# A change to a kernel

A Trainium2 kernel in Tile for eight cores. Each change is traced through the code before it is run; then its result is given, and at the end why.

## The inputs

From the reference program:

~~~python
kernel_name = 'mk_seq_postln_d1_jaxref_r8_fe7d10'
~~~

The reference program's inputs, by name, type and shape, before any split over the cores:

~~~text
L0_attn_x: bfloat16 [2, 1024, 128]
L0_attn_W_in: bfloat16 [128, 512]
L0_attn_conv_w: bfloat16 [256, 1, 4]
L0_attn_conv_b: bfloat16 [256]
L0_attn_W_x: bfloat16 [256, 32]
L0_attn_W_dt: bfloat16 [256, 256]
L0_attn_b_dt: bfloat16 [256]
L0_attn_A_log: bfloat16 [16]
L0_attn_D: bfloat16 [256]
L0_attn_W_out: bfloat16 [256, 128]
L0_ffn_w_g: bfloat16 [128, 8]
L0_ffn_c_fc: bfloat16 [8, 128, 512]
L0_ffn_c_proj: bfloat16 [8, 512, 128]
~~~

## The kernel

This version passes the check below.

~~~python
import contextlib
import concourse.bass as bass
import concourse.tile as tile
from concourse import mybir
A = mybir.AluOpType
F = mybir.ActivationFunctionType
ET = mybir.EngineType
AX = mybir.AxisListType
bf = mybir.dt.bfloat16
f32 = mybir.dt.float32
u32 = mybir.dt.uint32
G8 = [list(range(8))]
NQ = 2
T = 1024 // NQ
H = T // 2
CAP = 640.0
LN_EPS = 1e-5
POOL_B = {0: (2, 5), 1: (1, 3, 5)}
def input_shard_spec():
    return {
        "L0_attn_x": ("core_a", None, None),
        "L0_attn_W_dt": (None, ("core_b", "hbm")),
        "L0_attn_b_dt": (("core_b", "hbm"),),
    }
def kernel(tc, ins, outs):
    nc = tc.nc
    v, s, pl, pe, sp = nc.vector, nc.scalar, nc.gpsimd, nc.tensor, nc.sync
    x, W_in, conv_w, conv_b = (ins["L0_attn_" + k] for k in ("x", "W_in", "conv_w", "conv_b"))
    W_x, W_dt, b_dt, A_log = (ins["L0_attn_" + k] for k in ("W_x", "W_dt", "b_dt", "A_log"))
    Dp, W_out = ins["L0_attn_D"], ins["L0_attn_W_out"]
    w_g, c_fc, c_proj = ins["L0_ffn_w_g"], ins["L0_ffn_c_fc"], ins["L0_ffn_c_proj"]
    out = outs[0]
    with (
        tc.sbuf_pool(name="c", bufs=1) as c,
        tc.sbuf_pool(name="w", bufs=2) as w,
        tc.psum_pool(name="ps", bufs=1) as ps_,
    ):
        def P(tag, shape, dt_=f32, name=None):
            return ps_.tile(shape, dt_, tag=tag, name=name or tag, bufs={"r": 3, "m": 1, "y": 1, "e": 2, "f": 1}[tag])
        wu = c.tile([128, 256], bf, name="wu")
        v.memset(wu[:], 0.0)
        xt = [c.tile([128, 4, 128], bf, name=f"xt{q}") for q in range(NQ)]
        cwb = c.tile([128, 2, 128, 4], bf, name="cwb")
        Wi = c.tile([128, 256], bf, name="Wi")
        sp.dma_start(out=xt[0][:], in_=x[0, 0:T, :].rearrange("(p j) d -> p j d", j=4))
        cwf = conv_w[:].rearrange("c o k -> o (c k)")
        for m in range(2):
            s.dma_start(out=cwb[:, m].rearrange("p c k -> p (c k)"), in_=cwf[:, 512 * m:512 * m + 512].to_broadcast([128, 512]))
        sp.dma_start(out=Wi[:], in_=W_in[:, 0:256])
        sp.dma_start(out=xt[1][:], in_=x[0, T:2 * T, :].rearrange("(p j) d -> p j d", j=4))
        s.preload_act_table_set("silu_and_others")
        cb = c.tile([128, 2], bf, name="cb")
        s.dma_start(out=cb[:], in_=conv_b[:].rearrange("(m p) -> p m", p=128))
        Wd = c.tile([128, 2, 64], bf, name="Wd")
        sp.dma_start(out=Wd[:], in_=W_dt[:].rearrange("(m p) n -> p m n", p=128))
        Wx = c.tile([128, 2, 32], bf, name="Wx")
        sp.dma_start(out=Wx[:], in_=W_x[:].rearrange("(m p) n -> p m n", p=128))
        bd = c.tile([128, 1], bf, name="bd")
        for h in range(2):
            sp.dma_start(out=bd[64 * h:64 * h + 64, :], in_=b_dt[:].unsqueeze(1))
        Al = c.tile([16, 1], bf, name="Al")
        sp.dma_start(out=Al[:], in_=A_log[:].unsqueeze(1))
        Dt = c.tile([128, 2], bf, name="Dt")
        sp.dma_start(out=Dt[:], in_=Dp[:].rearrange("(m p) -> p m", p=128))
        Wf = c.tile([128, 8, 512], bf, name="Wf")
        sp.dma_start(out=Wf[:], in_=c_fc[:].rearrange("e p h -> p e h"))
        Wo = c.tile([128, 4, 128], bf, name="Wo")
        wg = c.tile([128, 8], bf, name="wg")
        Wp = c.tile([128, 8, 4, 128], bf, name="Wp")
        xow = [c.tile([128, 128], bf, name=f"xow{q}") for q in range(NQ)]
        def late_loads():
            sp.dma_start(out=Wp[:], in_=c_proj[:].rearrange("e (p k) d -> p e k d", k=4))
            for h in range(2):
                sp.dma_start(out=Wo[64 * h:64 * h + 64], in_=W_out[:].rearrange("(g p) d -> p g d", p=64))
        pid_v = v.partition_id()
        pid_p = pl.partition_id()
        g_v = v.snap(pid_v % 4)
        b4_v = v.snap((pid_v // 4) * 4)
        g_p = pl.snap(pid_p % 4)
        ones = c.tile([128, 512], bf, name="ones")
        pl.memset(ones[:], 1.0)
        E = c.tile([128, 384], bf, name="E")
        pl.affine_select(E[:], ones[:, 0:384], [[-1, 384]], A.is_equal, 0.0, base=128, channel_multiplier=1)
        ident = E[:, 128:256]
        rep = c.tile([128, 2, 8, 8, 16], bf, name="rep")
        R16 = c.tile([16, 8, 16], bf, name="R16")
        bs = c.tile([128, 8, 64], bf, name="bs")
        bs0 = c.tile([128, 8, 64], bf, name="bs0")
        T3 = c.tile([128, 4, 128], bf, name="T3")
        M8 = c.tile([128, 8, 128], bf, name="M8")
        FB = c.tile([128, 128], bf, name="FB")
        io8 = c.tile([128, 8], u32, name="io8")
        nhalf = c.tile([128, 1], f32, name="nhalf")
        hf = c.tile([128, 1], f32, name="hf")
        ygz = [c.tile([128, 8, 64], bf, name=f"yg{q}") for q in range(NQ)]
        Wk = c.tile([128, 4, 256], bf, name="Wk")
        WBC = c.tile([128, 2, 2, 8, 16], bf, name="WBC")
        sel = c.tile([128, 2, 64], bf, name="sel")
        selD = c.tile([128, 2, 64], bf, name="selD")
        wz = c.tile([128, 64], bf, name="wz")
        Ap = c.tile([128, 1], f32, name="Ap")
        bdf = c.tile([128, 1], f32, name="bdf")
        nbd = c.tile([128, 1], f32, name="nbd")
        c30 = c.tile([128, 1], f32, name="c30")
        eps = c.tile([128, 1], f32, name="eps")
        Apos = c.tile([128, 1], f32, name="Apos")
        xT = c.tile([128, 3 + 1024], bf, name="xT")
        xc = [c.tile([128, 2, T], bf, name=f"xc{q}") for q in range(NQ)]
        zs = [c.tile([128, H], bf, name=f"zs{q}") for q in range(NQ)]
        Br = [c.tile([128, T], bf, name=f"Br{q}") for q in range(NQ)]
        Cr = [c.tile([128, T], bf, name=f"Cr{q}") for q in range(NQ)]
        dt = [c.tile([128, H], bf, name=f"dt{q}") for q in range(NQ)]
        du = [c.tile([128, H], bf, name=f"du{q}") for q in range(NQ)]
        us = [c.tile([128, 8, 2, H], bf, name=f"us{q}") for q in range(NQ)]
        def warm(n, tag="e", N=256):
            d = P(tag, [128, 512], name="warm")
            for _ in range(n):
                pe.matmul(d[:, 0:N], wu[:, 0:128], wu[:, 0:N], start=True, stop=True)
        def conv_weights(m):
            v.tensor_tensor(Wk[:, :, 128 * m:128 * m + 128].rearrange("p k c -> p c k"), cwb[:, m],
                            Wi[:, 128 * m:128 * m + 128].unsqueeze(2).to_broadcast([128, 128, 4]), A.mult)
        def transpose_x(q):
            tp = P("fy"[q], [128, T], bf, name="tp")
            for j in range(4):
                pe.transpose(tp[:, 128 * j:128 * j + 128], xt[q][:, j, :], ident)
            dst = xT[:, 3 + q * T:3 + (q + 1) * T].rearrange("d (p j) -> d j p", j=4)
            src = tp[:].rearrange("d (j p) -> d j p", j=4)
            if q == 0:
                s.activation(dst, src, F.Copy)
            else:
                v.tensor_copy(dst, src)
        def conv(q):
            for m in range(2):
                ps = P("r", [128, T], name="xcp")
                for k in range(4):
                    pe.matmul(ps[:], Wk[:, k, 128 * m:128 * m + 128], xT[:, q * T + k:q * T + k + T], start=k == 0, stop=k == 3)
                s.activation(xc[q][:, m, :], ps[:], F.Silu, bias=cb[:, m:m + 1])
        def conv0():
            for m in range(2):
                for c0, c1 in ((0, H), (H, T)):
                    ps = P("r", [128, T], name="xcp")
                    for k in range(4):
                        pe.matmul(ps[:, c0:c1], Wk[:, k, 128 * m:128 * m + 128], xT[:, k + c0:k + c1], start=k == 0, stop=k == 3)
                    s.activation(xc[0][:, m, c0:c1], ps[:, c0:c1], F.Silu, bias=cb[:, m:m + 1])
        def zgate(q):
            ps = P("fm"[q], [128, H], name="zp")
            for h in range(2):
                pe.matmul(ps[64 * h:64 * h + 64, :], wz[:], xT[:, 3 + q * T + h * H:3 + q * T + (h + 1) * H], start=True, stop=True)
            s.activation(zs[q][:], ps[:], F.Silu)
        dtp, up, ex, eL = {}, {}, {}, {}
        def delta_mm(q):
            dtp[q] = P("e", [128, H], name="dtp")
            up[q] = P("e", [128, H], name="up")
            for m in range(2):
                for h in range(2):
                    pe.matmul(dtp[q][64 * h:64 * h + 64, :], Wd[:, m, :], xc[q][:, m, h * H:(h + 1) * H], start=m == 0, stop=m == 1)
            xm = w.tile([128, H], f32, tag="xm", name="xm")
            ex[q] = w.tile([128, H], f32, tag="ex", name="ex")
            if q == 0:
                v.tensor_scalar(xm[:], dtp[q][:], bdf[:], 30.0, A.add, A.min)
                s.activation(ex[q][:], xm[:], F.Exp)
            else:
                s.activation(xm[:], dtp[q][:], F.Relu, bias=nbd[:], scale=-1.0)
                s.activation(ex[q][:], xm[:], F.Exp, bias=c30[:], scale=-1.0)
        def up_mm(q):
            for m in range(2):
                for h in range(2):
                    pe.matmul(up[q][64 * h:64 * h + 64, :], sel[:, m, :], xc[q][:, m, h * H:(h + 1) * H], start=m == 0, stop=m == 1)
        def delta_ln(q):
            eL[q] = w.tile([128, H], f32, tag="L", name="L")
            s.activation(eL[q][:], ex[q][:], F.Ln, bias=1.0)
        def delta_dt(q):
            v.scalar_tensor_tensor(dt[q][:], dtp[q][:], bdf[:], eL[q][:], A.add, A.max)
        def delta_du(q):
            v.tensor_tensor(du[q][:], up[q][:], dt[q][:], A.mult)
        def u_dma(q, js):
            for j in js:
                for h in range(2):
                    k = 64 * h + 8 * j
                    sp.dma_start(out=us[q][:, j, h, :], in_=du[q][k:k + 8, :].unsqueeze(1).to_broadcast([8, 16, H]))
        def bc(q, a):
            dst = (Br, Cr)[a][q]
            ps = P("fm"[a], [128, T], name="bcp")
            for m in range(2):
                pe.matmul(ps[:], WBC[:, m, a].rearrange("p c n -> p (c n)"), xc[q][:, m, :], start=m == 0, stop=m == 1)
            s.activation(dst[:], ps[:], F.Copy)
        at, bt, ht, hct = {}, {}, {}, {}
        yps = {}
        def rep_mm(src, j):
            ps = P("r", [128, T], name="rp")
            for h in range(2):
                pe.matmul(ps[:, h * H:(h + 1) * H], rep[:, h, j].rearrange("k c n -> k (c n)"), src[:], start=True, stop=True)
            return ps
        def rep_a(q, j):
            act_a(q, j, rep_mm(dt[q], j))
        def act_a(q, j, ps):
            at[q, j] = w.tile([128, T], f32, tag="a", name="a", bufs=12)
            s.activation(at[q, j][:], ps[:], F.Exp, scale=Ap[:])
        def rep_u(q, j):
            ps = rep_mm(du[q], j)
            s.activation(us[q][:, j].rearrange("p h t -> p (h t)"), ps[:], F.Copy)
        def emit_b(q, j, src=None):
            t = w.tile([128, T], bf, tag="b", name="b", bufs=8)
            if src is None:
                src = us[q][:, j].rearrange("p h t -> p (h t)")
            (pl if j in POOL_B[q] else v).tensor_tensor(t[:], src, Br[q][:], A.mult)
            bt[q, j] = t
        def emit_scan(q, j):
            t = w.tile([128, T], bf, tag="h", name="hh", bufs=10)
            init = 0.0 if q == 0 else ht[q - 1, j][:, T - 1:T]
            v.tensor_tensor_scan(t[:], at[q, j][:], bt[q, j][:], init, A.mult, A.add)
            ht[q, j] = t
        def emit_hc(q, j, eng=None):
            t = w.tile([128, T], bf, tag="hc", name="hc", bufs=8)
            (eng or pl).tensor_tensor(t[:], ht[q, j][:], Cr[q][:], A.mult)
            hct[q, j] = t
        def emit_y(q, j):
            if j == 0:
                yps[q] = P("y", [128, H], name="y")
                for m in range(2):
                    for h in range(2):
                        pe.matmul(yps[q][64 * h:64 * h + 64, :], selD[:, m, :], xc[q][:, m, h * H:(h + 1) * H], start=m == 0, stop=False)
            for h in range(2):
                pe.matmul(yps[q][64 * h:64 * h + 64, :], bs[:, j, :], hct[q, j][:, h * H:(h + 1) * H], start=False, stop=j == 7)
        ya = [c.tile([128, 8, 64], bf, name=f"ya{q}") for q in range(NQ)]
        ca = [c.tile([128, 8, 16], bf, name=f"ca{q}") for q in range(NQ)]
        oa = [c.tile([128, 8, 128], bf, name=f"oa{q}") for q in range(NQ)]
        X = {}
        def gate_y(q):
            v.tensor_tensor(ygz[q][:, bass.ds(b4_v, 4), :], yps[q][:].rearrange("p (t s) -> p s t", s=4),
                            zs[q][:].rearrange("p (t s) -> p s t", s=4), A.mult)
        def exchange_y(q):
            n = X["cc"].remote_dma_broadcast_einops(ya[q][:], ygz[q][:], remote_sem=X["cc"].sems[q], rearrange="R p S f -> S p R f")
            X["cc"].wait_inc(X["cc"].sems[q], n, acquire=[ya[q][:]])
        def ln_stats(src):
            st = w.tile([128, 6], f32, tag="st", name="st")
            v.bn_stats(st[:], src)
            mv = w.tile([128, 2], f32, tag="mv", name="mv")
            v.bn_aggr(mv[:], st[:])
            rs = w.tile([128, 1], f32, tag="rs", name="rs")
            ve = w.tile([128, 1], f32, tag="ve", name="ve")
            v.tensor_scalar(ve[:], mv[:, 1:2], LN_EPS, None, A.add)
            pl.tensor_tensor(rs[:], ve[:], nhalf[:], A.pow)
            return mv, rs
        def ln_stats_act(q, src):
            st = w.tile([128, 6], f32, tag="st", name="st")
            v.bn_stats(st[:], src)
            mv = w.tile([128, 2], f32, tag="mv", name="mv")
            v.bn_aggr(mv[:], st[:])
            rs = w.tile([128, 1], f32, tag="rs", name="rs")
            if q == 0:
                lv = w.tile([128, 1], f32, tag="lv", name="lv")
                s.activation(lv[:], mv[:, 1:2], F.Ln, bias=eps[:])
                s.activation(rs[:], lv[:], F.Exp, scale=-0.5)
            else:
                s.activation(rs[:], mv[:, 1:2], F.Abs_reciprocal_sqrt, bias=eps[:])
            return mv, rs
        xb = [c.tile([128, 128], bf, name=f"xb{q}") for q in range(NQ)]
        oh = [c.tile([128, 2, 8], bf, name=f"oh{q}") for q in range(NQ)]
        ohp = c.tile([128, NQ, 2, 8], f32, name="ohp")
        pw = [c.tile([128, 2], f32, name=f"pw{q}") for q in range(NQ)]
        xT1 = [c.tile([128, 128], bf, name=f"xT1_{q}") for q in range(NQ)]
        tk, nms = {}, {}
        nmean = c.tile([128, 1], f32, name="nmean")
        def tokens_r(q):
            tk[q] = P("m", [128, 128], name="po")
            pe.matmul(tk[q][:], ident, xow[q][:], start=True, stop=False)
        def tokens_a(q):
            po = tk[q]
            for r in range(8):
                for h in range(2):
                    hs = slice(64 * h, 64 * h + 64)
                    pe.matmul(po[hs, :], ya[q][hs, r, :], Wo[hs, r % 4, :], start=False, stop=r == 7)
            if q == 0:
                rp7 = rep_mm(dt[1], 7)
                emit_scan(1, 2)
            tk[q] = (po,) + ln_stats_act(q, po[:])
            if q == 0:
                nms["rp7"] = rp7
                emit_b(1, 6)
                v.tensor_scalar(nmean[:], tk[q][1][:, 0:1], -1.0, None, A.mult)
        def tokens_b(q):
            sx, mv, rs = tk[q]
            if q == NQ - 1:
                v.tensor_scalar(xb[q][:], sx[:], mv[:, 0:1], rs[:], A.subtract, A.mult)
            else:
                nm = w.tile([128, 1], f32, tag="nm", name="nm")
                s.activation(nm[:], nmean[:], F.Copy, scale=rs[:])
                s.activation(xb[q][:], sx[:], F.Identity, bias=nm[:], scale=rs[:])
                act_a(1, 7, nms["rp7"])
            tp = P("y" if q == NQ - 1 else "f", [128, 128], bf, name="tp1")
            pe.transpose(tp[:], xb[q][:], ident)
            tk[q] = tp
        def tokens_c(q):
            if q == NQ - 1:
                v.tensor_copy(xT1[q][:], tk[q][:])
            else:
                s.activation(xT1[q][:], tk[q][:], F.Copy)
        gt = {}
        def gate_l(q):
            lp = gt[q] = P("m", [128, 8], name="lp")
            pe.matmul(lp[:], xT1[q][:], wg[:], start=True, stop=True)
        def gate_max(q):
            tv = gt[q, "v"] = w.tile([128, 8], f32, tag="tv", name="tv")
            v.max(tv[:], gt[q][:])
        def gate_ix(q):
            tv = gt[q, "v"]
            ti = gt[q, "i"] = w.tile([128, 8], u32, tag="ti", name="ti")
            v.max_index(ti[:], tv[:], gt[q][:])
            d = w.tile([128, 1], f32, tag="d", name="d")
            v.tensor_tensor(d[:], tv[:, 0:1], tv[:, 1:2], A.subtract)
            tk[q] = d
        def gate_oh(q):
            v.tensor_tensor(oh[q][:], io8[:].unsqueeze(1).to_broadcast([128, 2, 8]),
                            gt[q, "i"][:, 0:2].unsqueeze(2).to_broadcast([128, 2, 8]), A.is_equal)
        def gate_t(q):
            t = w.tile([128, 1], f32, tag="t", name="t")
            s.activation(t[:], tk[q][:], F.Tanh, scale=0.5)
            tk[q] = t
        def gate_b(q):
            if q == 0:
                for k in range(2):
                    s.activation(pw[q][:, k:k + 1], tk[q][:], F.Identity, bias=hf[:], scale=0.5 - k)
                for k in range(2):
                    s.activation(ohp[:, q, k, :], oh[q][:, k, :], F.Copy, scale=pw[q][:, k:k + 1])
                return
            for k in range(2):
                v.tensor_scalar(pw[q][:, k:k + 1], tk[q][:], 0.5 - k, 0.5, A.mult, A.add)
            v.tensor_tensor(ohp[:, q], oh[q][:], pw[q][:].unsqueeze(2).to_broadcast([128, 2, 8]), A.mult)
        def ffn(q, tags, sizes, after):
            ggs = {}
            eo = {}
            def fc(e):
                ps = P("m" if (q, e) == (1, 3) else "r", [128, 4, 128], name="fp")
                for k in range(4):
                    pe.matmul(ps[:, k, :], Wf[:, e].rearrange("d (p k) -> d k p", k=4)[:, k, :], xT1[q][:], start=True, stop=True)
                ggs[e] = w.tile([128, 4, 128], bf, tag="gg", name="gg", bufs=5)
                s.activation(ggs[e][:], ps[:], F.Gelu)
            first = [sum(sizes[:i]) for i in range(len(sizes))]
            def proj(e):
                i = max(i for i in range(len(sizes)) if first[i] <= e)
                if e == first[i]:
                    eo[i] = P(tags[i], [128, sizes[i], 128], name="eo")
                for k in range(4):
                    pe.matmul(eo[i][:, e - first[i], :], ggs[e][:, k, :], Wp[:, e, k, :], start=k == 0, stop=k == 3)
            after(-1, eo)
            ahead = 3 + q
            for e in range(ahead):
                fc(e)
                if e == 1:
                    after(-0.7, eo)
            after(-0.5, eo)
            for e in range(8):
                if e + ahead < 8:
                    fc(e + ahead)
                proj(e)
                after(e, eo)
            return eo
        def exchange_oh(q):
            n = X["cc"].remote_dma_broadcast_einops(ca[q][:], oh[q][:].rearrange("p k e -> p (k e)"),
                                                    remote_sem=X["cc"].sems[2 + q], repeat="R p f -> S p R f")
            X["cc"].wait_inc(X["cc"].sems[2 + q], n, acquire=[ca[q][:]])
        cnt = {}
        csum = c.tile([128, 2, 16], bf, name="csum")
        def count(q2):
            if q2 == 0:
                cnt["b"] = P("f", [128, NQ, 2, 8], name="base")
            base = cnt["b"]
            first = q2 == 0
            def add(o, m, src, stop=False):
                nonlocal first
                pe.matmul(o, m, src, start=first, stop=stop)
                first = False
            def flat(q):
                return base[:, q].rearrange("p k e -> p (k e)")
            all_ = ones[:, 0:128]
            for r in range(8):
                add(flat(q2), M8[:, r, :], ca[q2][:, r, :])
            if q2 == 1:
                add(flat(0), FB[:], csum[:, 0, :])
                for g in range(2):
                    add(base[:, :, 1, :], all_, csum[:, g, 0:8].unsqueeze(1).to_broadcast([128, NQ, 8]), stop=g == 1)
            else:
                for r in range(8):
                    add(flat(1), all_ if r < 4 else FB[:], ca[q2][:, r, :])
                for r in range(8):
                    add(base[:, :, 1, :], all_, ca[q2][:, r, 0:8].unsqueeze(1).to_broadcast([128, NQ, 8]))
            return base
        def weights():
            base = count(1)
            kw = w.tile([128, 2, 8], f32, tag="kw", name="kw")
            v.scalar_tensor_tensor(kw[:], base[:, 1], CAP, ohp[:, 1], A.is_lt, A.mult)
            k0 = w.tile([128, 2, 8], f32, tag="k0", name="k0")
            v.scalar_tensor_tensor(k0[:], base[:, 0], CAP, oh[0][:], A.is_lt, A.mult)
            keep = w.tile([128, 2], f32, tag="keep", name="keep")
            v.tensor_reduce(keep[:], k0[:], AX.X, A.add)
            wq = w.tile([128, 8], f32, tag="wq", name="wq")
            v.tensor_tensor(wq[:], kw[:, 0, :], kw[:, 1, :], A.add)
            return wq, keep
        S0 = {}
        so0 = c.tile([128, 128], f32, name="so0")
        def choices0(k, e0, n):
            if e0 == 0:
                S0["mk", k] = c.tile([128, 8, 128], bf, name=f"mk{k}")
            v.tensor_tensor(S0["mk", k][:, e0:e0 + n, :], eo0[e0 // 4][:, e0 % 4:e0 % 4 + n, :],
                            ohp[:, 0, k, e0:e0 + n].unsqueeze(2).to_broadcast([128, n, 128]), A.mult)
        def choices_mm(k, hf):
            if (k, hf) == (0, 0):
                S0["s"] = P("e", [128, 2, 128], name="S0")
            S0[k] = S0["s"][:, k, :]
            for e in range(4 * hf, 4 * hf + 4):
                pe.matmul(S0[k], ident, S0["mk", k][:, e, :], start=k + e == 0, stop=k == 1 and e == 7)
        def finish(q, so_, mv, rs):
            ob = c.tile([128, 128], bf, name=f"ob{q}")
            (pl, v)[q].tensor_scalar(ob[:], so_[:], mv[:, 0:1], rs[:], A.subtract, A.mult)
            dst = out[:, q * T:(q + 1) * T, :].rearrange("b (p g) d -> p b (g d)", g=4)
            n = X["cc"].remote_dma_broadcast_einops(oa[q][:], ob[:], remote_sem=X["cc"].sems[4 + q], repeat="R p f -> S p R f")
            X["cc"].wait_inc(X["cc"].sems[4 + q], n, acquire=[oa[q][:]])
            sp.dma_start(out=dst, in_=oa[q][:].rearrange("p (b g) d -> p b (g d)", b=2))
        with tc.manual_schedule(engines={ET.Activation, ET.PE, ET.DVE, ET.Pool, ET.SP}):
            v.memset(xT[:, 0:3], 0.0)
            v.memset(c30[:], 30.0)
            v.memset(eps[:], LN_EPS)
            warm(9)
            transpose_x(0)
            warm(3)
            for m in range(2):
                conv_weights(m)
            v.tensor_copy(R16[:], ident[0:16, 0:16].unsqueeze(1).to_broadcast([16, 8, 16]))
            for m in range(2):
                v.tensor_copy(sel[:, m, :], E[:, bass.ds(g_v * 64 + (128 - 128 * m), 64)])
            for m in range(2):
                v.tensor_copy(WBC[:, m], Wx[:, m, :].rearrange("p (a n) -> p a n", a=2).unsqueeze(2).to_broadcast([128, 2, 8, 16]))
            v.tensor_copy(bdf[:], bd[:])
            v.tensor_scalar(nbd[:], bd[:], -1.0, 30.0, A.mult, A.add)
            conv0()
            transpose_x(1)
            for h in range(2):
                r = slice(64 * h, 64 * h + 64)
                pl.tensor_copy(rep[r, h].rearrange("k j c n -> k (j c) n"),
                               ident[r, 64 * h:64 * h + 64].unsqueeze(2).to_broadcast([64, 64, 16]))
                pl.memset(rep[r, 1 - h], 0.0)
            pl.affine_select(bs0[:], ones[:].rearrange("p (j k) -> p j k", j=8), [[128, 8], [-16, 64]], A.is_ge, 0.0,
                             base=0, channel_multiplier=1)
            pl.affine_select(bs[:], bs0[:], [[-128, 8], [16, 64]], A.is_ge, 0.0, base=15, channel_multiplier=-1)
            pl.iota(io8[:], [[1, 8]], base=0, channel_multiplier=0)
            for q in range(NQ):
                pl.tensor_copy(xow[q][:], xt[q][:, bass.ds(g_p, 1), :].rearrange("p o d -> p (o d)"))
            pl.memset(T3[:, 0, :], 0.0)
            for k, op in ((1, A.is_gt), (2, A.is_ge)):
                pl.affine_select(T3[:, k, :], ones[:, 0:128], [[1, 128]], op, 0.0, base=0, channel_multiplier=-1)
            pl.memset(T3[:, 3, :], 1.0)
            pl.memset(nhalf[:], -0.5)
            pl.memset(hf[:], 0.5)
            for q in range(NQ):
                pl.memset(ygz[q][:], 0.0)
            def masks():
                for r in range(8):
                    k = pl.snap((pid_p + (7 - r)) // 8 + pid_p // 4)
                    pl.tensor_copy(M8[:, r, :], T3[:, bass.ds(k + (r < 4), 1), :].rearrange("p o t -> p (o t)"))
                pl.tensor_copy(FB[:], T3[:, bass.ds((pid_p // 4) * 3, 1), :].rearrange("p o t -> p (o t)"))
            s.preload_act_table_set("natural_log_exp_and_others")
            delta_mm(0)
            Aps = P("m", [128, 512], name="Aps")
            pe.matmul(Aps[:, 0:1], R16[:].rearrange("k c n -> k (c n)"), Al[:], start=True, stop=True)
            s.activation(Apos[:], Aps[:, 0:1], F.Exp)
            delta_ln(0)
            bc(0, 0)
            up_mm(0)
            warm(9, "y")
            delta_dt(0)
            v.tensor_scalar(Ap[:], Apos[:], -1.0, None, A.mult)
            delta_du(0)
            u_dma(0, range(2, 8))
            late_loads()
            rep_a(0, 0)
            emit_b(0, 0, rep_mm(du[0], 0)[:])
            rep_u(0, 1)
            rep_a(0, 1)
            bc(0, 1)
            xs = contextlib.ExitStack()
            X["cc"] = xs.enter_context(tc.collective(replica_groups=G8, sems=6, shared_outs=[t[:] for t in ya + ca + oa]))
            masks()
            pl.dma_start(out=wz[:], in_=W_in[:, bass.ds(g_p * 64 + 256, 64)])
            for m in range(2):
                pl.tensor_scalar(selD[:, m, :], sel[:, m, :], Dt[:, m:m + 1], None, A.mult)
            pl.dma_start(out=wg[:], in_=w_g[:, :])
            emit_b(0, 2)
            emit_b(0, 1)
            emit_scan(0, 0)
            emit_hc(0, 0)
            for j in range(2, 7):
                rep_a(0, j)
            s.preload_act_table_set("silu_and_others")
            conv(1)
            for q in range(NQ):
                zgate(q)
            s.preload_act_table_set("natural_log_exp_and_others")
            emit_scan(0, 1)
            emit_b(0, 3)
            emit_hc(0, 1)
            emit_b(0, 5)
            emit_scan(0, 2)
            emit_b(0, 4)
            emit_hc(0, 2)
            emit_y(0, 0)
            emit_scan(0, 3)
            emit_hc(0, 3)
            emit_y(0, 1)
            emit_scan(0, 4)
            emit_b(0, 6)
            delta_mm(1)
            delta_ln(1)
            rep_a(0, 7)
            up_mm(1)
            warm(6, "m")
            emit_hc(0, 4)
            emit_y(0, 2)
            emit_scan(0, 5)
            emit_hc(0, 5)
            emit_y(0, 3)
            warm(8, "m")
            emit_scan(0, 6)
            emit_hc(0, 6)
            bc(1, 0)
            emit_b(0, 7)
            delta_dt(1)
            delta_du(1)
            u_dma(1, range(3, 8))
            rep_a(1, 0)
            b10 = rep_mm(du[1], 0)
            rep_u(1, 1)
            rep_a(1, 1)
            emit_scan(0, 7)
            emit_hc(0, 7)
            emit_b(1, 0, b10[:])
            emit_b(1, 1)
            emit_scan(1, 0)
            rep_u(1, 2)
            bc(1, 1)
            emit_y(0, 4)
            emit_y(0, 5)
            emit_y(0, 6)
            emit_y(0, 7)
            rep_a(1, 2)
            emit_b(1, 3)
            for j in range(3, 6):
                rep_a(1, j)
            emit_b(1, 2)
            gate_y(0)
            exchange_y(0)
            emit_hc(1, 0)
            emit_scan(1, 1)
            emit_b(1, 4)
            emit_b(1, 5)
            rep_a(1, 6)
            tokens_r(0)
            tokens_a(0)
            warm(8, "e")
            emit_y(1, 0)
            emit_hc(1, 1)
            tokens_b(0)
            tokens_c(0)
            s.preload_act_table_set("gelu_and_others")
            emit_scan(1, 3)
            emit_b(1, 7)
            emit_hc(1, 2)
            emit_hc(1, 3)
            def after0(e, eo):
                if e == -1:
                    gate_l(0)
                    emit_scan(1, 4)
                    gate_max(0)
                    emit_scan(1, 5)
                    gate_ix(0)
                    emit_scan(1, 6)
                    gate_oh(0)
                    emit_hc(1, 4)
                    emit_hc(1, 5)
                    exchange_oh(0)
                    emit_hc(1, 6)
                    emit_scan(1, 7)
                    emit_hc(1, 7, v)
                if e == -0.5:
                    emit_y(1, 1)
                    emit_y(1, 2)
                    warm(2, "f")
                if e == 2:
                    gate_t(0)
                    gate_b(0)
                if e in (0, 1, 2):
                    emit_y(1, e + 3)
                if e == 3:
                    emit_y(1, 6)
                    emit_y(1, 7)
                    gate_y(1)
                    exchange_y(1)
            eo0 = ffn(0, "ee", (4, 4), after0)
            s.preload_act_table_set("abs_reciprocal_sqrt_and_small")
            choices0(0, 0, 4)
            choices0(1, 0, 4)
            choices0(0, 4, 4)
            tokens_r(1)
            tokens_a(1)
            count(0)
            choices_mm(0, 0)
            choices_mm(1, 0)
            choices_mm(0, 1)
            s.preload_act_table_set("gelu_and_others")
            choices0(1, 4, 2)
            tokens_b(1)
            choices0(1, 6, 2)
            choices_mm(1, 1)
            tokens_c(1)
            wts = {}
            def after(e, eo):
                if e == -1:
                    gate_l(1)
                    gate_max(1)
                    gate_ix(1)
                    gate_oh(1)
                    exchange_oh(1)
                if e == -0.7:
                    gate_t(1)
                if e == -0.5:
                    with nc.allow_low_precision("counts of at most 4"):
                        v.tensor_reduce(csum[:], ca[1][:].rearrange("p (g r) f -> p g f r", g=2), AX.X, A.add)
                    gate_b(1)
                if e == 0:
                    wts["w"] = weights()
            eo1 = ffn(1, "yefrr", (2, 2, 2, 1, 1), after)
            wq, keep = wts["w"]
            mup = [c.tile([128, n, 128], bf, name=f"mu{i}") for i, n in enumerate((2, 2, 2, 1, 1))]
            mus = [mup[e // 2][:, e % 2, :] if e < 6 else mup[e - 3][:, 0, :] for e in range(8)]
            def mul(i):
                v.tensor_tensor(mup[i][:], eo1[i][:], wq[:, 2 * i:2 * i + 2].unsqueeze(2).to_broadcast([128, 2, 128]), A.mult)
            def mu1(e):
                v.tensor_scalar(mus[e], eo1[e - 3][:, 0, :], wq[:, e:e + 1], None, A.mult)
            def rstd(mv):
                rs = w.tile([128, 1], f32, tag="rs", name="rs")
                s.activation(rs[:], mv[:, 1:2], F.Abs_reciprocal_sqrt, bias=eps[:])
                return rs
            s.preload_act_table_set("abs_reciprocal_sqrt_and_small")
            t = w.tile([128, 128], f32, tag="t0", name="t0")
            mv, st = {}, {}
            for q in range(NQ):
                st[q] = w.tile([128, 6], f32, tag="st", name="st")
                mv[q] = w.tile([128, 2], f32, tag="mv", name="mv")
            v.scalar_tensor_tensor(t[:], S0[0], keep[:, 0:1], xb[0][:], A.mult, A.add)
            mul(0)
            v.scalar_tensor_tensor(so0[:], S0[1], keep[:, 1:2], t[:], A.mult, A.add)
            v.bn_stats(st[0][:], so0[:])
            mul(1)
            v.bn_aggr(mv[0][:], st[0][:])
            ve = w.tile([128, 1], f32, tag="ve", name="ve")
            pl.tensor_scalar(ve[:], mv[0][:, 1:2], LN_EPS, None, A.add)
            rs0 = w.tile([128, 1], f32, tag="rs", name="rs")
            pl.tensor_tensor(rs0[:], ve[:], nhalf[:], A.pow)
            finish(0, so0, mv[0], rs0)
            mul(2)
            mu1(6)
            mu1(7)
            so1 = P("m", [128, 128], name="so")
            pe.matmul(so1[:], ident, xb[1][:], start=True, stop=False)
            for e in range(8):
                pe.matmul(so1[:], ident, mus[e], start=False, stop=e == 7)
            v.bn_stats(st[1][:], so1[:])
            v.bn_aggr(mv[1][:], st[1][:])
            rs1 = rstd(mv[1])
            finish(1, so1, mv[1], rs1)
            xs.close()
~~~

## The check

Each version is built for the chip and then run in the instruction-level simulator with its race detector on. The run must end, and the outputs must be finite and agree with the reference within bounds. A version can fail by a data race, a semaphore race, a deadlock, NaN or inf, wrong values, a read of memory that it has not written, or a refusal by the build. The simulator fills memory that was never written with NaN and refuses most reads of bytes that still belong to an earlier tile. Tile gives a tile its slot at its first write; tiles of one tag take their slots in the order in which the code first writes them, while other ready work may be reordered; a deadlock over slots is found when the kernel is built. The race detector takes semaphore waits and drains, with what follows from them, as order. Queue order serves between TensorE's matmuls and transposes, except in the row-tile case below; on another engine it does not order a compute instruction's write after an earlier compute instruction's read, whatever the distance. It also counts as data races, when nothing orders them, two engines on one PSUM bank and 32-partition quadrant, reads included; two matmuls from different row tiles of one tiling mode into one bank and quadrant; and two Pool instructions in which different Q7 cores both read or both write the same 16 partitions, the cores being counted from each operand's start partition. A wait on an engine's compute instruction covers its earlier compute instructions. Most reads of SBUF or PSUM bytes last written under another tensor's name are refused, padding included.

## Change 1, to the kernel above

~~~diff
--- before.py
+++ after.py
@@ -412,7 +412,7 @@
                 pe.matmul(S0[k], ident, S0["mk", k][:, e, :], start=k + e == 0, stop=k == 1 and e == 7)
         def finish(q, so_, mv, rs):
             ob = c.tile([128, 128], bf, name=f"ob{q}")
-            (pl, v)[q].tensor_scalar(ob[:], so_[:], mv[:, 0:1], rs[:], A.subtract, A.mult)
+            v.tensor_scalar(ob[:], so_[:], mv[:, 0:1], rs[:], A.subtract, A.mult)
             dst = out[:, q * T:(q + 1) * T, :].rearrange("b (p g) d -> p b (g d)", g=4)
             n = X["cc"].remote_dma_broadcast_einops(oa[q][:], ob[:], remote_sem=X["cc"].sems[4 + q], repeat="R p f -> S p R f")
             X["cc"].wait_inc(X["cc"].sems[4 + q], n, acquire=[oa[q][:]])
@@ -652,14 +652,12 @@
             v.bn_stats(st[0][:], so0[:])
             mul(1)
             v.bn_aggr(mv[0][:], st[0][:])
-            ve = w.tile([128, 1], f32, tag="ve", name="ve")
-            pl.tensor_scalar(ve[:], mv[0][:, 1:2], LN_EPS, None, A.add)
             rs0 = w.tile([128, 1], f32, tag="rs", name="rs")
-            pl.tensor_tensor(rs0[:], ve[:], nhalf[:], A.pow)
-            finish(0, so0, mv[0], rs0)
+            pl.tensor_scalar(rs0[:], mv[0][:, 1:2], LN_EPS, -0.5, A.add, A.pow)
             mul(2)
             mu1(6)
             mu1(7)
+            finish(0, so0, mv[0], rs0)
             so1 = P("m", [128, 128], name="so")
             pe.matmul(so1[:], ident, xb[1][:], start=True, stop=False)
             for e in range(8):
~~~

### Trace

1. Inventory.
 - Hunk 1: `finish` computes `ob` with `v.tensor_scalar` for both q; only q=0 changes, from Pool to VectorE. Buffers: `ob0`, `so0`, `mv[0]`, `rs0`.
 - Hunk 2a: the tile `ve` (tag "ve") and two Pool instructions go; one `pl.tensor_scalar(rs0[:], mv[0][:, 1:2], LN_EPS, -0.5, A.add, A.pow)` replaces them. `nhalf` loses this reader.
 - Hunk 2b: `finish(0, so0, mv[0], rs0)` moves below `mul(2)`, `mu1(6)`, `mu1(7)`. It carries the send and wait on `sems[4]` and the SP store.

2. The value of `rs0`. Before: ve = var + 1e-5, then ve ** nhalf with `pl.memset(nhalf[:], -0.5)`. After: (var + 1e-5) ** -0.5 in one instruction, op0 add with the first scalar and op1 pow with the second. The operand order gives base = var + eps and exponent = -0.5, not the reverse. The base is positive, at least 1e-5 up to rounding, so no NaN arises from pow. The intermediate was stored as f32 before, so precision stays comparable.

3. Is the instruction legal on Pool? Output `rs0` is [128,1] f32 in SBUF; input `mv[0][:, 1:2]` is [128,1] f32 from `w`, also SBUF, so the PSUM ban does not bite. Pool already runs pow in `pl.tensor_tensor(rs[:], ve[:], nhalf[:], A.pow)` form, already runs a tensor_scalar with the immediate `LN_EPS`, and already ran a two-op tensor_scalar (`A.subtract, A.mult`) in the old `finish(0)`. The combination add then pow with two immediates is new. The Trainium skill does not say which ALU operations Pool's tensor_scalar takes, so a residual build risk stays open here.

4. Is the VectorE form of `finish(0)` legal? `so0` is `c.tile([128, 128], f32)` in SBUF, `ob` is bf16 SBUF, and the scalars `mv[0][:, 0:1]` and `rs0` are both f32. The Trainium skill, on VectorE scalar operands, requires two [P,1] scalars to share a dtype; they do. There is one tensor input and every operand starts at partition 0, so no two-input quadrant problem exists.

5. Does the data arrive in order? Writers: `v.scalar_tensor_tensor(so0[:], ...)` and `v.bn_aggr(mv[0][:], st[0][:])` on VectorE, `rs0` on Pool. The same-engine reads are tracked tile accesses, and the cross-engine read of `rs0` by VectorE likewise gets a wait from Tile, since all four are named pool tiles. `manual_schedule` fixes the order; the same region already relied on such waits, for instance VectorE reading ACT's `rs1` in `finish(1)`.

6. Slots of tag "rs", bufs 2. First writes: tokens q0 by ACT (slot 0), tokens q1 by ACT (slot 1), `rs0` by Pool (slot 0), `rs1` by ACT (slot 1). The last reader of slot 0 is `s.activation(xb[q][:], ... scale=rs[:])` in `tokens_b(0)`, long before. Slot 1's last reader is `tokens_b(1)`'s VectorE instruction. Tag "mv": tokens q0, tokens q1, `mv[0]`, `mv[1]`; `mv[0]`'s tile now has its last reader in the delayed `finish(0)`, but `mv[1]` takes the other slot. No later "mv" or "rs" tile follows, so the delay blocks nothing.

7. Does dropping `ve` leave a dangling user? The other `ve` is in `ln_stats`, and no printed call reaches it; `tokens_a` calls `ln_stats_act`. `nhalf` is written and unread, which is harmless.

8. Could the moved `finish(0)` form a cycle? VectorE now runs `bn_aggr(mv[0])`, `mul(2)`, `mu1(6)`, `mu1(7)`, the `ob0` instruction, then `bn_stats(st[1][:], so1[:])`. `mul(2)` and the two `mu1` need `eo1` of the finished `ffn(1)` and `wq`; none needs `ob0`. The `ob0` instruction waits for Pool's `rs0`, which waits only for `bn_aggr`. PE's `so1` needs `mus[0..7]`, all queued before. `so1`'s bank "m" was released by earlier work; its allocation order is unchanged. There is no loop.

9. Semaphores: `sems[4 + q]` still gets one send and one wait each, `finish(0)` ahead of `finish(1)` on every core. No other exchange lies between the old and new places, so the order of collective calls is unchanged across eight cores. The SP store of `oa[0]` follows its own wait, with no other SP instruction crossed.

10. Races: `ob0` is a fresh bufs=1 tile, written once by VectorE and read by the send. Pool and VectorE both only read `mv[0]`. VectorE touches no new PSUM bank in `finish(0)`. Pool's removed neighbour leaves the new instruction dependent on VectorE alone, all operands starting at partition 0.

11. Weighing: no ordering, slot or value fault appears. The riskiest new access is VectorE's read of `rs0` from Pool, closed by Tile's tracking of the tile. The remaining doubt is the build's view of add and pow in one Pool tensor_scalar. The forecast is a pass.

Verdict before the run: it passes the check (chance of passing: 85 in 100).

### Result

The version was refused by the build.

~~~text
AssertionError: tensor_scalar on nc.gpsimd: op0=add and op1=pow must each be one of bypass, add, subtract, mult, max, min, is_equal, is_gt, is_ge, is_le, is_lt, the Pool engine's TENSOR_SCALAR op set (neuron-cc: NCC_IXCG966 "Instruction engine check failed (Pool)"; a bit-vector op pair is a Vector-engine-only form there, NCC_IBIR766). not_equal and the bit-vector ops run on nc.vector.tensor_scalar; divide, pow, mod and abs_max on neither engine's tensor_scalar
~~~

## Trying a fix

The message refuses a `tensor_scalar` on `nc.gpsimd` with op0=add and op1=pow. Only `pl.tensor_scalar(rs0[:], mv[0][:, 1:2], LN_EPS, -0.5, A.add, A.pow)` has that pair, and change 1 added it. Add is in the listed Pool set; pow is not, and the message rules pow out on VectorE's form too, so changing the engine to `v` is no cure. The kernel passed before because its pow was a `pl.tensor_tensor` with `nhalf`. Steps 3 and 11 left this as a doubt only. The repair has to supply (var + LN_EPS) ** -0.5. Restoring the pair with `ve` would do it, but `rstd(mv[0])` keeps the fold into one instruction, with `eps` as the bias, as `rs1` already does. No other `tensor_scalar` printed uses pow.

~~~diff
--- before.py
+++ after.py
@@ -653,6 +653,5 @@
             mul(1)
             v.bn_aggr(mv[0][:], st[0][:])
-            rs0 = w.tile([128, 1], f32, tag="rs", name="rs")
-            pl.tensor_scalar(rs0[:], mv[0][:, 1:2], LN_EPS, -0.5, A.add, A.pow)
+            rs0 = rstd(mv[0])
             mul(2)
             mu1(6)
~~~

`rstd` is defined above this line, and `abs_reciprocal_sqrt_and_small` is preloaded before it. ScalarE needs only `bn_aggr` of `mv[0]`; the two "rs" tiles keep their order in two slots, and `ob0` waits on VectorE for `rs0`, so no cycle forms. The new risk is the table's accuracy for q=0, but q=1 uses the same function within bounds. The moved `finish(0)` could still hide a second fault; that weighs little. Chance of passing: 93 in 100.

The patched version passed the check.

The run confirms that the build takes the patched lines and that the results stay within bounds; the patched version was not run on a chip. The patch cures the fault but gives up Pool as the engine for `rs0`. The forecast's "ScalarE needs only `bn_aggr`" is false: `rstd` also reads `eps`, written by `v.memset(eps[:], LN_EPS)`. `nhalf` now serves only the uncalled `ln_stats`, so its memset could go.

## Why change 1 failed

An instruction's ALU operations must lie in the set that this instruction has on its engine, and each of the two operations of a `tensor_scalar` on Pool is tested by itself. The rule comes from the message. The other order of the two, or another exponent, would be refused as well. Before the change the exponent came from the tile `nhalf` in a different instruction, and the `tensor_scalar` beside it held one legal operation.

On a chip. The build refuses this version, so no program exists and nothing reaches a chip.

The trace in hindsight. Step 3 reached the deciding line and left the new combination open. It noted that Pool already ran pow, but as `tensor_tensor`, and that it ran a two-op `tensor_scalar` with `A.subtract, A.mult`. Neither shows pow inside a `tensor_scalar`. Step 11 then weighed the open point as a small doubt and forecast a pass.

The printed kernel held a hint, not proof: both uses of `A.pow` in it are a `pl.tensor_tensor` against `nhalf`, a tile filled with -0.5, and no printed `tensor_scalar` uses pow, though the fused form is shorter. Code that takes a detour round a shorter form is a reason to ask whether that form is legal.

Step 10 has a slip: it says that Pool and VectorE both only read `mv[0]`, though VectorE writes it in `v.bn_aggr(mv[0][:], st[0][:])`, ahead of both reads, as step 5 lists. Step 10 also calls the new instruction dependent on VectorE alone, and step 8 says that `rs0` waits only for `bn_aggr`. Both leave out the slot: the write of `rs0` also has to come after ScalarE's last read of the earlier tile in slot 0, in `tokens_b(0)`, which step 6 names. The conclusions of both steps stand, since that read is long past and needs nothing from `finish(0)`. Steps 4 and 9, on the VectorE form of `finish(0)` and its later place, hold, and the patched version keeps both edits.

To carry over. When a change fuses instructions, gives one a new ALU op or moves it to another engine, check each ALU op against that instruction's op set on that engine: pow accepted in Pool's `tensor_tensor` says nothing of `tensor_scalar`, which refuses it on Pool and on VectorE.
